# A change to a kernel

A Trainium2 kernel in raw Bass. Each change is traced through the code before it is run; then its result is given, and at the end why.

## The inputs

From the reference program:

~~~python
kernel_name = 'mk_sandwich_d1_jaxref_r8_a5c188'
~~~

The reference program's inputs, by name, type and shape:

~~~text
L0_attn_query: float32 [32, 256, 128]
L0_attn_Wq: float32 [128, 128]
L0_attn_Wk: float32 [128, 128]
L0_attn_Wv: float32 [128, 128]
L0_attn_Wo: float32 [128, 128]
L0_attn_bo: float32 [128]
L0_ffn_router_w: float32 [128, 8]
L0_ffn_router_b: float32 [8]
L0_ffn_w1: float32 [8, 128, 512]
L0_ffn_b1: float32 [8, 512]
L0_ffn_w2: float32 [8, 512, 128]
L0_ffn_b2: float32 [8, 128]
L0_ffn_ow1: float32 [128, 512]
L0_ffn_ob1: float32 [512]
L0_ffn_ow2: float32 [512, 128]
L0_ffn_ob2: float32 [128]
~~~

## The kernel

This version passes the check below. Parts that the changes do not touch are left out, as marked.

~~~python
from contextlib import ExitStack
import concourse.bass as bass
from concourse import mybir
F32 = mybir.dt.float32
F32R = mybir.dt.float32r
BF16 = mybir.dt.bfloat16
I32 = mybir.dt.int32
ALU = mybir.AluOpType
ACT = mybir.ActivationFunctionType
AX = mybir.AxisListType
B, T, D = 32, 256, 128
NH, DH = 16, 8
P = 128
TT = T // P
NT = B * TT
HG = 4
G = NH // HG
SLOT = 32
NE, CAP, HID = 8, 160, 512
HC = HID // P
N = B * T
SLOTS = NE * CAP
HALF = CAP // 2
NEG = -1.0e30
SM_SCALE = float(DH) ** -0.5
EPS = 1e-5
MAGIC = 1597463007.0
LAST = 2 * N
class Steps:
    def __init__(self, eng, sem, base):
        self.eng, self.sem, self.value = eng, sem, base
    def did(self, ins):
        ins.then_inc(self.sem, 1)
        self.value = self.value + 1
    def skip(self, n):
        self.eng.sem_inc(self.sem, n)
        self.value = self.value + n
    def wait(self, plain=None):
        self.eng.wait_ge(self.sem, self.value)
        if plain is not None:
            settle(self.eng, plain)
def rsqrt(nc, st, var, y, h, t, between=None):
    v = nc.vector
    other = between or (lambda k: None)
    st.did(v.tensor_scalar(h, var, EPS, None, ALU.add))
    other(0)
    st.wait()
    st.did(v.tensor_scalar(t.bitcast(I32), h.bitcast(I32), 1, None, ALU.arith_shift_right))
    other(1)
    st.wait()
    st.did(v.tensor_scalar(y.bitcast(I32), t.bitcast(I32), -1.0, MAGIC, ALU.mult, ALU.add))
    other(2)
    for k in range(3):
        st.wait()
        st.did(v.tensor_tensor(t, y, y, ALU.mult))
        other(3 * k + 3)
        st.wait()
        st.did(v.scalar_tensor_tensor(t, t, -0.5, h, ALU.mult, ALU.mult))
        other(3 * k + 4)
        st.wait()
        st.did(v.scalar_tensor_tensor(y, t, 1.5, y, ALU.add, ALU.mult))
        other(3 * k + 5)
    st.wait()
RSQRT_STEPS = 12
ROUTE = 26
CREDIT = 1
def settle(eng, passed):
    eng.sem_inc(passed, 1)
def wait(eng, sem, value):
    if isinstance(value, int) and value <= 0:
        return
    eng.wait_ge(sem, value)
def layer_kernel(nc, x, w_qkvo, bo, cos, sin, masks, eye, router_w, router_b, w1, b1, w2, b2,
                 ow1, ob1, ow2, ob2, tri, rank_table, tokens, idx_init, out, slot_tok, x1_dram):
    ctx = ExitStack()
    with ctx:
        phase1 = ExitStack()
        def sb(name, shape, dt=F32, held=ctx):
            return held.enter_context(nc.sbuf_tensor(name, shape, dt))
        def pb(name, shape, dt=F32):
            return ctx.enter_context(nc.psum_tensor(name, shape, dt))
        def sem(name):
            return ctx.enter_context(nc.semaphore(name))
        x_sb = sb("x_sb", [P, N])
# ... lines 85 to 87 left out
        bo_sb = sb("bo_sb", [P, D])
# ... lines 89 to 104 left out
        rank_c = sb("rank_c", [P, 2, NE])
        tok_id = sb("tok_id", [P, NT], I32)
        xn = sb("xn", [P, TT, D], held=phase1)
        ln_st = sb("ln_st", [P, 2 * TT, 6], held=phase1)
        ln_mv = sb("ln_mv", [P, 2 * TT, 2], held=phase1)
        ln_y = sb("ln_y", [P, 2 * TT], held=phase1)
        ln_h = sb("ln_h", [P, 2 * TT], held=phase1)
        ln_t = sb("ln_t", [P, 2 * TT], held=phase1)
        xnT = sb("xnT", [P, T], held=phase1)
        rope_c = sb("rope_c", [P, TT, 2 * NH, DH], held=phase1)
        rope_s = sb("rope_s", [P, TT, 2 * NH, DH], held=phase1)
# ... lines 116 to 124 left out
        NPB = 4
# ... lines 126 to 128 left out
        o_tok = sb("o_tok", [P, TT, NH, DH], held=phase1)
        o_tokT = sb("o_tokT", [P, T], held=phase1)
        at = sb("at", [P, TT, D], held=phase1)
        a_st = sb("a_st", [P, TT, 6], held=phase1)
        a_mv = sb("a_mv", [P, TT, 2], held=phase1)
        a_y = sb("a_y", [P, TT], held=phase1)
        a_h = sb("a_h", [P, TT], held=phase1)
        a_t = sb("a_t", [P, TT], held=phase1)
        xn2 = sb("xn2", [P, TT, D], held=phase1)
        xn2T_now = sb("xn2T_now", [P, T], held=phase1)
        phase1.close()
# ... lines 140 to 150 left out
        QUAD = 4
# ... lines 152 to 161 left out
        KT = NE * 2
# ... lines 163 to 171 left out
        NW = 4
# ... lines 173 to 180 left out
        ps_b = pb("ps_b", [P, 512])
        consts_in = sem("consts_in")
        x_first = sem("x_first")
        x_rest = sem("x_rest")
# ... lines 185 to 187 left out
        norms_step = sem("norms_step")
        xn_ready = sem("xn_ready")
        xn2_ready = sem("xn2_ready")
        xt_done = sem("xt_done")
# ... lines 192 to 215 left out
        otokT_done = sem("otokT_done")
        otokT_ready = sem("otokT_ready")
        y_done = sem("y_done")
        attn_step = sem("attn_step")
        xn2t_done = sem("xn2t_done")
        xn2T_ready = sem("xn2T_ready")
        xn2T_kept = sem("xn2T_kept")
        lg_psum = sem("lg_psum")
        lg_ready = sem("lg_ready")
        dve_passed = sem("dve_passed")
# ... lines 226 to 251 left out
        res_step = sem("res_step")
        res_ready = sem("res_ready")
        res_stored = sem("res_stored")
        NORMS = 4 * TT + RSQRT_STEPS
        ATT = 1 + 2 * TT + RSQRT_STEPS + TT + 1
        STEPS2 = NT // QUAD
        OVER = 1 + 2 * QUAD + RSQRT_STEPS + QUAD + 1
        YE = 3
# ... lines 260 to 263 left out
        def _(sp):
            xt = x.rearrange("(n p) d -> p n d", p=P)
            xs = x_sb[:].rearrange("p (n d) -> p n d", d=D)
            first = 3 * TT
            sp.dma_start(xs[:, 0:first, :], xt[:, 0:first, :]).then_inc(x_first, 16)
            for dst, src in ((w_sb[:], w_qkvo), (bo_sb[:], bo), (cos_sb[:], cos), (sin_sb[:], sin),
                             (mask_f[:], masks), (eye_f[:], eye), (rw_sb[:], router_w),
                             (rb_sb[:], router_b)):
                sp.dma_start(dst, src).then_inc(consts_in, 16)
            sp.dma_start(xs[:, first:, :], xt[:, first:, :]).then_inc(x_rest, 16)
            sp.dma_start(slot_tok, idx_init).then_inc(table_init, 16)
            for dst, src in ((ow1_sb[:], ow1), (ow2_sb[:], ow2.rearrange("(m p) d -> p m d", p=P)),
                             (ob1_sb[:], ob1), (ob2_sb[:], ob2), (b1_sb[:], b1), (b2_sb[:], b2),
                             (tri_f[:], tri), (rank_c[:], rank_table), (tok_id[:], tokens)):
                sp.dma_start(dst, src).then_inc(late_in, 16)
            sp.wait_ge(attn_step, ATT * B)
            sp.dma_start(x1_dram.rearrange("(n p) d -> p n d", p=P), xs).then_inc(x1_stored, 16)
            sp.wait_ge(lg_ready, B)
            sp.wait_ge(xn2T_kept, B)
            sp.dma_start(w2_sb[:], w2.rearrange("e (m p) d -> p e m d", p=P)).then_inc(w2_in, 16)
            for e in range(NW):
                sp.dma_start(w1_sb[e][:], w1[e]).then_inc(w1_in[e], 16)
            ot = out.rearrange("(n p) d -> p n d", p=P)
            with sp.Fori(0, STEPS2 // 2) as k:
                for par in range(2):
                    i = k * 2 + par
                    sp.wait_ge(over_step, OVER * (i + 1) + CREDIT)
                    sp.dma_start(ot[:, bass.ds(i * QUAD, QUAD), :], fin[par][:])\
                        .then_inc(out_stored[par], 16)
            for e in range(NW, NE):
                sp.wait_ge(he_done, HC * (e - NW + 1))
                sp.dma_start(w1_sb[e - NW][:], w1[e]).then_inc(w1_in[e - NW], 16)
        @block.vector
        def _(dve):
# ... lines 298 to 302 left out
            def rotary(b):
                dve.wait_ge(qkv_done, TT * (b + 1))
                wait(dve, rope_ready, b)
                qk = ps_w[:, :, 0:2 * D].rearrange("p t (h d) -> p t h d", d=DH)
                full = [P, TT, 2 * NH, DH]
                half = [P, TT, 2 * NH, DH // 2]
                h = DH // 2
                v.tensor_tensor(rope_c[:], qk, cos_sb[:].unsqueeze(2).broadcast_to(full), ALU.mult)
                v.tensor_tensor(rope_s[:, :, :, 0:h], qk[:, :, :, h:],
                                sin_sb[:, :, 0:h].unsqueeze(2).broadcast_to(half), ALU.mult)
                v.tensor_tensor(rope_s[:, :, :, h:], qk[:, :, :, 0:h],
                                sin_sb[:, :, h:].unsqueeze(2).broadcast_to(half),
                                ALU.mult).then_inc(rope_parts, 1)
            def spread_k(b, par, half):
                dve.wait_ge(kt_done, 2 * b + half + 1)
                q = slice(32 * (HG - 1), P)
                v.tensor_copy(k_diag[par][q, 2 * half:2 * half + 2, HG - 1, :],
                              ps_w[q, half].rearrange("p (g t) -> p g t", t=T)).then_inc(kdiag_dve, 1)
            def row_max(b, u):
                g, k = divmod(u, 3)
                dve.wait_ge(sa_done, 12 * b + u + 1)
                if k == 0:
                    o = neg_max[:, 0, HG * g:HG * g + HG]
                    i = ps_a[u % 2][:].rearrange("p (h k) -> p h k", h=HG)
                else:
                    o = neg_max[:, 1, HG * g + 2 * (k - 1):HG * g + 2 * k]
                    i = ps_a[u % 2][:].rearrange("p (h k) -> p h k", h=2)
                v.tensor_reduce(o, i, AX.X, ALU.max, negate=True).then_inc(max_done, 1)
            def shift(b, par, half):
                dve.wait_ge(max_done, 12 * b + 6 * half + 6)
                h = slice(NH // 2 * half, NH // 2 * (half + 1))
                st = Steps(dve, shift_step, 4 * b + 2 * half)
                st.did(v.tensor_copy(aug[par][:, :, h, 24], neg_max[:, :, h]))
                st.wait()
                st.did(v.tensor_tensor(aug[par][:, :, h, 25], neg_max[:, :, h],
                                       aug[par][:, :, h, 24].bitcast(F32), ALU.subtract))
            def divide(b, t):
                dve.wait_ge(otok_psum, 2 * b + t + 1)
                st = Steps(dve, norm_step, 4 * b + 2 * t)
                o = ps_b[:].rearrange("p (h s) -> p h s", s=SLOT)
                if t == 0:
                    wait(dve, otokT_done, b)
                st.did(v.reciprocal(rden[:], o[:, :, DH]))
                st.wait()
                st.did(v.tensor_tensor(o_tok[:, t], o[:, :, 0:DH],
                                       rden[:].unsqueeze(2).broadcast_to([P, NH, DH]), ALU.mult))
            def attn_norm(b, between):
                dve.wait_ge(y_done, b + 1)
                st = Steps(dve, attn_step, ATT * b)
                st.did(v.tensor_tensor(at[:], ps_b[:, 0:T].rearrange("p (t d) -> p t d", t=TT),
                                       bo_sb[:].unsqueeze(1).broadcast_to([P, TT, D]), ALU.add))
                st.wait(dve_passed)
                for t in range(TT):
                    st.did(v.bn_stats(out=a_st[:, t], in_=at[:, t]))
                st.wait(dve_passed)
                for t in range(TT):
                    st.did(v.bn_aggr(out=a_mv[:, t], in_=a_st[:, t]))
                st.wait()
                rsqrt(nc, st, a_mv[:, :, 1], a_y[:], a_h[:], a_t[:], between)
                for t in range(TT):
                    st.did(v.tensor_scalar(at[:, t], at[:, t], a_mv[:, t, 0:1], a_y[:, t:t + 1],
                                           ALU.subtract, ALU.mult))
                st.wait()
                row = x_sb[:, bass.ds(b * T, T)]
                st.did(v.tensor_tensor(row, row, at[:].rearrange("p t d -> p (t d)"), ALU.add))
            def in_norms(n, has):
                rows = [(c, n - 1, c, xn2) for c in range(TT) if has(n - 1)]
                rows += [(c + TT, n + 3, c, xn) for c in range(TT) if has(n + 3)]
                if not rows:
                    return
                tile = lambda b, t: x_sb[:, bass.ds(b * T + t * D, D)]
                if has(n - 1):
                    dve.wait_ge(attn_step, (n - 1) * ATT + ATT)
                if has(n + 3):
                    dve.wait_ge(x_first if isinstance(n, int) and n < 0 else x_rest, 16)
                settle(dve, dve_passed)
                st = Steps(dve, norms_step, (n + 3) * NORMS)
                for c, b, t, _ in rows:
                    st.did(v.bn_stats(out=ln_st[:, c], in_=tile(b, t)))
                st.wait(dve_passed)
                for c, b, t, _ in rows:
                    st.did(v.bn_aggr(out=ln_mv[:, c], in_=ln_st[:, c]))
                if len(rows) < 2 * TT:
                    st.skip(2 * TT)
                st.wait()
                cs = slice(rows[0][0], rows[-1][0] + 1)
                rsqrt(nc, st, ln_mv[:, cs, 1], ln_y[:, cs], ln_h[:, cs], ln_t[:, cs])
                if has(n - 1):
                    wait(dve, xn2t_done, n - 1)
                if has(n + 3):
                    wait(dve, xt_done, n + 3)
                for c, b, t, dst in rows:
                    last = v.tensor_scalar(dst[:, t], tile(b, t), ln_mv[:, c, 0:1], ln_y[:, c:c + 1],
                                           ALU.subtract, ALU.mult)
                    if t == TT - 1:
                        last.then_inc(xn2_ready if dst is xn2 else xn_ready, 1)
            def logits_out(b):
                dve.wait_ge(lg_psum, b + 1)
                v.tensor_tensor(logits[:, bass.ds(b * TT, TT), :],
                                ps_b[:, 0:TT * NE].rearrange("p (t e) -> p t e", e=NE),
                                rb_sb[:].unsqueeze(1).broadcast_to([P, TT, NE]),
                                ALU.add).then_inc(lg_ready, 1)
            def step(n, par, has):
                f1, f2, b2 = has(n + 2), has(n + 1), has(n - 1)
                def maxima(*units):
                    if f2:
                        for u in units:
                            row_max(n + 1, u)
                if f2:
                    spread_k(n + 1, 1 - par, 0)
                    spread_k(n + 1, 1 - par, 1)
                if has(n - 2):
                    logits_out(n - 2)
                if b2:
                    divide(n - 1, 0)
                maxima(0)
                if b2:
                    divide(n - 1, 1)
                maxima(1, 2, 3)
                if f1:
                    rotary(n + 2)
                maxima(4, 5)
                if f2:
                    shift(n + 1, 1 - par, 0)
                if b2:
                    attn_norm(n - 1, lambda k: maxima(k // 2 + 6) if k % 2 == 0 else None)
                else:
                    maxima(*range(6, 12))
                if f2:
                    shift(n + 1, 1 - par, 1)
                in_norms(n, has)
            steady(dve, step)
            dve.wait_ge(late_in, 16 * 9)
            dve.wait_ge(lg_ready, B)
            st = Steps(dve, route_step, 0)
            st.did(v.memset(ones_b[:], 1.0))
# ... lines 439 to 477 left out
            def layer_norm(st, src, dst, stats, mv, y, h, t, n):
                for k in range(n):
                    st.did(v.bn_stats(out=stats[:, k], in_=src[:, k]))
                st.wait(dve_passed)
                for k in range(n):
                    st.did(v.bn_aggr(out=mv[:, k], in_=stats[:, k]))
                st.wait()
                rsqrt(nc, st, mv[:, :, 1], y[:], h[:], t[:])
                for k in range(n):
                    st.did(v.tensor_scalar(dst[:, k], src[:, k], mv[:, k, 0:1], y[:, k:k + 1],
                                           ALU.subtract, ALU.mult))
# ... lines 489 to 548 left out
        def _(pool):
# ... lines 550 to 562 left out
            def sum_rope(b):
                pool.wait_ge(rope_parts, b + 1)
                wait(pool, hi_ready, b)
                wait(pool, aug_ready, b)
                gp.tensor_tensor(rope[:], rope_c[:], rope_s[:], ALU.add).then_inc(rope_ready, 1)
            def low_parts(b, par):
                pool.wait_ge(hi_ready, b + 1)
                a = aug[par]
                gp.tensor_tensor(a[:, :, 0:NH, 16:24], rope[:, :, 0:NH],
                                 a[:, :, 0:NH, 0:8].bitcast(F32), ALU.subtract)
                gp.tensor_tensor(a[:, :, NH:, 8:16], rope[:, :, NH:],
                                 a[:, :, NH:, 0:8].bitcast(F32), ALU.subtract)
                gp.memset(a[:, :, 0:NH, 24:26].bitcast(F32), 0.0).then_inc(aug_ready, 1)
            def keep_v(b, par):
                pool.wait_ge(vraw_ready, b + 1)
                wait(pool, pv_done, NH * (b - 1))
                settle(pool, pool_passed)
                gp.tensor_copy(v_aug[par][:, :, :, 0:DH], v_raw[:]).then_inc(vaug_ready, 1)
            def causal(b, j):
                J = NH * b + j
                pool.wait_ge(exp_done, J + 1)
                settle(pool, pool_passed)
                pr = probs[j % NPB]
                d = pr[:, 0:2 * P].rearrange("p (a q) -> p a q", a=2)
                gp.affine_select(out=d, in_=d, compare_op=ALU.is_ge, fill=zero, base=0,
                                 pattern=[[0, 2], [1, P]], channel_multiplier=-1)
                e = pr[:, 2 * P:3 * P]
                gp.affine_select(out=e, in_=e, compare_op=ALU.is_ge, fill=zero, base=-1,
                                 pattern=[[-1, P]], channel_multiplier=1).then_inc(sel_done, 1)
            def keep_xn2T(b):
                pool.wait_ge(xn2T_ready, b + 1)
                settle(pool, pool_passed)
                gp.tensor_copy(xn2T[:, bass.ds(b * T, T)], xn2T_now[:]).then_inc(xn2T_kept, 1)
            def step(n, par, has):
                for j in range(NH):
                    if has(n):
                        causal(n, j)
                    if has(n - 2) and j == 0:
                        keep_xn2T(n - 2)
                    if has(n + 1) and j == 3:
                        keep_v(n + 1, 1 - par)
                    if has(n + 2) and j == 8:
                        sum_rope(n + 2)
                    if has(n + 2) and j == 10:
                        low_parts(n + 2, par)
            steady(pool, step)
            pool.wait_ge(table_init, 16)
            pool.wait_ge(route_step, ROUTE)
            def scatter_lot(k2, par):
# ... lines 612 to 620 left out
                for c in range(QUAD):
                    gp.indirect_dma_start(
                        out=slot_tok, out_offset=bass.IndirectOffsetOnAxis(ap=lot_slot[par][:, c:c + 1], axis=0),
                        in_=lot_tok[par][:, c:c + 1], in_offset=None, bounds_check=SLOTS - 1,
                        oob_is_err=False).then_inc(scattered[par], 16)
            for par in range(2):
                scatter_lot(0, par)
# ... lines 628 to 654 left out
        def _(act):
            s = nc.scalar
            def evict_xnT(b):
                act.wait_ge(xt_done, b + 1)
                wait(act, qkv_done, TT * b)
                s.copy(xnT[:], ps_w[:, 0, 0:T]).then_inc(xnT_ready, 1)
            def evict_v(b):
                act.wait_ge(rope_parts, b + 1)
                wait(act, vaug_ready, b)
                s.copy(v_raw[:], ps_w[:, :, 2 * D:3 * D].rearrange("p t (h d) -> p t h d", d=DH))\
                    .then_inc(vraw_ready, 1)
            def high_parts(b, par):
                act.wait_ge(rope_ready, b + 1)
                a = aug[par]
                s.copy(a[:, :, :, 0:8], rope[:])
                s.copy(a[:, :, 0:NH, 8:16], rope[:, :, 0:NH])
                s.copy(a[:, :, NH:, 16:24], rope[:, :, NH:]).then_inc(hi_ready, 1)
            def spread_k(b, par, half, c):
                act.wait_ge(kt_done, 2 * b + half + 1)
                q = slice(32 * c, 32 * c + 32)
                last = s.copy(k_diag[par][q, 2 * half:2 * half + 2, c, :],
                              ps_w[q, half].rearrange("p (g t) -> p g t", t=T))
                if c == HG - 2:
                    last.then_inc(kdiag_act, 1)
            def evict_q(b, half, dst, shifted, ready):
                act.wait_ge(qt_done, 4 * b + 2 * shifted + half + 1)
                s.copy(dst[:, 2 * half:2 * half + 2, :],
                       ps_w[:, half].rearrange("p (g t) -> p g t", t=T)).then_inc(ready, 1)
            def exps(b, j):
                J = NH * b + j
                act.wait_ge(s_done, J + 1)
                wait(act, pv_done, J - NPB + 1)
                s.activation(probs[j % NPB][:], ps_s[j % 2][:, P:4 * P], ACT.Exp,
                             scale=SM_SCALE).then_inc(exp_done, 1)
            def evict_oT(b, g):
                act.wait_ge(pv_done, NH * b + HG * (g + 1))
                s.copy(oT[:, g, :], ps_o[:, 0:T]).then_inc(oT_ready, 1)
            def evict_otokT(b):
                act.wait_ge(otokT_done, b + 1)
                s.copy(o_tokT[:], ps_b[:, 0:T]).then_inc(otokT_ready, 1)
            def evict_xn2T(b):
                act.wait_ge(xn2t_done, b + 1)
                wait(act, xn2T_kept, b)
                s.copy(xn2T_now[:], ps_b[:, 0:T]).then_inc(xn2T_ready, 1)
            def step(n, par, has):
                spread = {0: ((0, 0), (0, 1)), 1: ((0, 2), (1, 0)), 2: ((1, 1),), 3: ((1, 2),)}
                f1, f2, b2 = has(n + 2), has(n + 1), has(n - 1)
                for j in range(NH):
                    if has(n):
                        exps(n, j)
                    if b2 and j == 2:
                        evict_oT(n - 1, 3)
                    if f2 and j == 3:
                        evict_q(n + 1, 0, qT_max, 0, qtmax_ready)
                    if f2:
                        for half, c in spread.get(j, ()):
                            spread_k(n + 1, 1 - par, half, c)
                    if f1 and j == 4:
                        evict_xnT(n + 2)
                    if f2 and j == 5:
                        evict_q(n + 1, 1, qT_max, 0, qtmax_ready)
                    if b2 and j == 5:
                        evict_otokT(n - 1)
                    if has(n) and j in (6, 10, 14):
                        evict_oT(n, (j - 6) // 4)
                    if f1 and j == 8:
                        evict_v(n + 2)
                    if f1 and j == 9:
                        high_parts(n + 2, par)
                    if f2 and j == 11:
                        evict_q(n + 1, 0, qT[1 - par], 1, qT_ready)
                if f2:
                    evict_q(n + 1, 1, qT[1 - par], 1, qT_ready)
                if b2:
                    evict_xn2T(n - 1)
            act.wait_ge(ones_ready, 1)
            steady(act, step)
            act.wait_ge(late_in, 16 * 9)
# ... lines 733 to 754 left out
        def _(pe):
# ... lines 756 to 758 left out
            def xn_T(b):
                pe.wait_ge(xn_ready, b + 1)
                wait(pe, qtmax_ready, 2 * b - 1)
                for t in range(TT):
                    last = tr(ps_w[:, 0, t * P:(t + 1) * P], xn[:, t], eye_f[:])
                last.then_inc(xt_done, 1)
            def qkv(b, t):
                if t == 0:
                    pe.wait_ge(xnT_ready, b + 1)
                else:
                    wait(pe, qtmax_ready, 2 * b)
                mm(ps_w[:, t, 0:3 * D], xnT[:, t * P:(t + 1) * P], w_sb[:, 0:3 * D])\
                    .then_inc(qkv_done, 1)
            def aug_T(par, first, half):
                for g in (2 * half, 2 * half + 1):
                    for t in range(TT):
                        last = tr(w_flat[:, g * T + t * P:g * T + t * P + P].bitcast(F32R),
                                  aug[par][:, t, first + HG * g:first + HG * g + HG, :]
                                  .rearrange("p h s -> p (h s)"), eye_r[:])
                return last
            def k_T(b, par, half):
                pe.wait_ge(aug_ready, b + 1)
                wait(pe, qT_ready, 2 * b - 1 + half)
                aug_T(par, NH, half).then_inc(kt_done, 1)
            def q_T(b, par, half, shifted):
                if shifted:
                    pe.wait_ge(shift_step, 4 * b + 2 * half + 2)
                    after = b + 2 if not isinstance(b, int) else min(b + 2, B)
                    pe.wait_ge(rope_parts, after)
                    pe.wait_ge(vraw_ready, after)
                else:
                    pe.wait_ge(kdiag_act, 2 * b + half + 1)
                    pe.wait_ge(kdiag_dve, 2 * b + half + 1)
                aug_T(par, 0, half).then_inc(qt_done, 1)
            def max_scores(b, par, u):
                g, k = divmod(u, 3)
                if u in (0, 6):
                    pe.wait_ge(qtmax_ready, 2 * b + 1 + u // 6)
                wait(pe, max_done, 12 * b + u - 1)
                bank = ps_a[u % 2][:]
                if k == 0:
                    keys = k_diag[par][:, g, :, 0:P]
                    q = qT_max[:, g, 0:P]
                else:
                    keys = k_diag[par][:, g, 2 * (k - 1):2 * k, :]
                    q = qT_max[:, g, P:T]
                mm(bank, eye_b[:], mask_sb[:, min(k, 1), :], start=True, stop=False)
                mm(bank, q, keys, start=False, stop=True).then_inc(sa_done, 1)
            def scores(b, par, j):
                J = NH * b + j
                g, c = divmod(j, HG)
                if j in (0, NH // 2):
                    pe.wait_ge(qT_ready, 2 * b + 1 + j // (NH // 2))
                wait(pe, exp_done, J - 1)
                bank = ps_s[j % 2]
                mm(bank[:, 0:T], k_diag[par][:, g, c, P:T], qT[par][:, g, :])
                mm(bank[:, T:2 * T], k_diag[par][:, g, c, 0:P], qT[par][:, g, :])\
                    .then_inc(s_done, 1)
            def values(b, par, j):
                J = NH * b + j
                g, c = divmod(j, HG)
                if j == 0:
                    pe.wait_ge(vaug_ready, b + 1)
                pe.wait_ge(sel_done, J + 1)
                if c == 0:
                    wait(pe, oT_ready, G * b + g)
                pr = probs[j % NPB]
                q = slice(32 * c, 32 * c + 32)
                mm(ps_o[q, 0:T], v_aug[par][:, 0, j, :], pr[:, P:3 * P], start=True, stop=False,
                   tile_position=(0, 32 * c))
                mm(ps_o[q, P:T], v_aug[par][:, 1, j, :], pr[:, 0:P], start=False, stop=True,
                   tile_position=(0, 32 * c)).then_inc(pv_done, 1)
            def o_T(b, t):
                if t == 0:
                    pe.wait_ge(oT_ready, G * b + G)
                    wait(pe, lg_ready, b)
                else:
                    pe.wait_ge(norm_step, 4 * b + 2)
                for g in range(G):
                    last = tr(ps_b[:, g * P:(g + 1) * P], oT[:, g, t * P:(t + 1) * P], eye_f[:])
                last.then_inc(otok_psum, 1)
            def otok_T(b):
                pe.wait_ge(norm_step, 4 * b + 4)
                for t in range(TT):
                    last = tr(ps_b[:, t * P:(t + 1) * P],
                              o_tok[:, t].rearrange("p h d -> p (h d)"), eye_f[:])
                last.then_inc(otokT_done, 1)
            def project(b):
                pe.wait_ge(otokT_ready, b + 1)
                for t in range(TT):
                    last = mm(ps_b[:, t * P:(t + 1) * P], o_tokT[:, t * P:(t + 1) * P],
                              w_sb[:, 3 * D:4 * D])
                last.then_inc(y_done, 1)
            def xn2_T(b):
                pe.wait_ge(xn2_ready, b + 1)
                for t in range(TT):
                    last = tr(ps_b[:, t * P:(t + 1) * P], xn2[:, t], eye_f[:])
                last.then_inc(xn2t_done, 1)
            def route(b):
                pe.wait_ge(xn2T_ready, b + 1)
                for t in range(TT):
                    last = mm(ps_b[:, t * NE:(t + 1) * NE], xn2T_now[:, t * P:(t + 1) * P], rw_sb[:])
                last.then_inc(lg_psum, 1)
            def step(n, par, has):
                units = {4: (0, 1), 5: (2,), 6: (3,), 7: (4, 5), 8: (6,), 9: (7,), 10: (8,), 11: (9,),
                         12: (10,), 13: (11,)}
                f1, f2, b2 = has(n + 2), has(n + 1), has(n - 1)
                for j in range(NH):
                    if has(n):
                        scores(n, par, j)
                    if f2 and j == 0:
                        k_T(n + 1, 1 - par, 0)
                        k_T(n + 1, 1 - par, 1)
                    if j >= 3 and has(n):
                        values(n, par, j - 3)
                    if j < 3 and b2:
                        values(n - 1, 1 - par, j + 13)
                    if has(n - 2) and j == 1:
                        route(n - 2)
                    if f2 and j == 2:
                        q_T(n + 1, 1 - par, 0, False)
                    if b2 and j in (3, 4):
                        o_T(n - 1, j - 3)
                    if f2:
                        for u in units.get(j, ()):
                            max_scores(n + 1, 1 - par, u)
                    if f1 and j == 4:
                        xn_T(n + 2)
                    if b2 and j == 5:
                        otok_T(n - 1)
                    if f2 and j == 5:
                        q_T(n + 1, 1 - par, 1, False)
                    if f1 and j in (5, 6):
                        qkv(n + 2, j - 5)
                    if b2 and j == 7:
                        project(n - 1)
                    if f2 and j == 10:
                        q_T(n + 1, 1 - par, 0, True)
                if f2:
                    q_T(n + 1, 1 - par, 1, True)
                if b2:
                    xn2_T(n - 1)
            pe.wait_ge(consts_ready, 1)
            pe.wait_ge(ones_ready, 1)
            steady(pe, step)
            def hidden(i):
                for m in range(HC):
                    wait(pe, hid_ready, i * HC + m - HC + 1)
                    mm(h_bank[m], ow1_sb[:, m * P:(m + 1) * P], xn2T[:, bass.ds(i * QUAD * P, QUAD * P)])\
                        .then_inc(h_done, 1)
            pe.sem_inc(yov_done, 2)
            def over(i, par):
                pe.wait_ge(hid_ready, i * HC + HC)
                if not isinstance(i, int) or i >= 2:
                    pe.wait_ge(over_step, (i - 2) * OVER + 1 + CREDIT)
                for c in range(QUAD):
                    for m in range(HC):
                        last = mm(y_bank[par][:, c * D:(c + 1) * D], hid[par][:, m, c * P:(c + 1) * P],
                                  ow2_sb[:, m, :], start=(m == 0), stop=(m == HC - 1))
                last.then_inc(yov_done, 1)
            pe.wait_ge(late_in, 16 * 9)
            pe.wait_ge(xn2T_kept, B)
# ... lines 921 to 947 left out
            def expert_hidden(k, c):
                e = k * NW + c
                pe.wait_ge(w1_in[c], k * 16 + 16)
                for m in range(HC):
                    pe.wait_ge(hid_e_ready, e * HC + m - HC + 1 + HC)
                    mm(h_bank[m][:, 0:CAP], w1_sb[c][:, m * P:(m + 1) * P],
                       xgT[:, bass.ds(e * CAP, CAP)]).then_inc(he_done, 1)
            def expert_out(k, c):
                e = k * NW + c
                pe.wait_ge(hid_e_ready, e * HC + HC + HC)
                pe.wait_ge(ye_read, e * YE - 2 * YE + 1 + 2 * YE)
                for t in range(2):
                    for m in range(HC):
                        last = mm(y_bank[c % 2][0:HALF, t * D:(t + 1) * D],
                                  hid_e[c % 2][:, m, t * HALF:(t + 1) * HALF],
                                  w2_sb[:, bass.ds(e, 1), m, :],
                                  start=(m == 0), stop=(m == HC - 1))
                last.then_inc(ye_done, 1)
            with pe.Fori(0, NE // NW) as k:
                for c in range(NW):
# ... lines 968 to 971 left out
def steady(eng, step):
    def edge(n):
        step(n, n % 2, lambda b: 0 <= b < B)
    for n in range(-3, 3):
        edge(n)
    with eng.Fori(0, (B - 6) // 2) as i:
        for k in (3, 4):
            step(i * 2 + k, k % 2, lambda b: True)
    for n in range(B - 3, B + 2):
        edge(n)
_INS = ("x", "w_qkvo", "bo", "cos", "sin", "masks", "eye", "router_w", "router_b", "w1", "b1", "w2",
        "b2", "ow1", "ob1", "ow2", "ob2", "tri", "rank_table", "tokens", "idx_init")
def shape_tables(np):
# ... lines 985 to 993 left out
    masks = np.stack([np.tile(causal, (1, HG)), np.tile(window, (1, 2))], 1).astype(np.float32)
# ... lines 995 to 1001 left out
def kernel(**inputs):
# ... lines 1003 to 1006 left out
    rows = lambda v, n=P: np.ascontiguousarray(np.broadcast_to(v[None], (n, *v.shape)))
# ... lines 1008 to 1023 left out
    for name in _INS:
        arr = np.ascontiguousarray(data[name])
        dram[f"in_{name}"] = arr
        args.append(nc.dram_tensor(f"in_{name}", arr.shape, mybir.dt.from_np(arr.dtype), kind="ExternalInput").ap())
    out = nc.dram_tensor("out_x", (N, D), F32, kind="ExternalOutput").ap()
    slot_tok = nc.dram_tensor("slot_tok", (SLOTS, 1), I32, kind="Internal").ap()
    x1_dram = nc.dram_tensor("x1_dram", (N, D), F32, kind="Internal").ap()
# ... lines 1031 to 1034 left out
~~~

## The check

Each version is built for the chip and then run in the instruction-level simulator with its race detector on. The run must end, and the outputs must be finite and agree with the reference within bounds. A version can fail by a data race, a semaphore race, a deadlock, NaN or inf, wrong values, a read of memory that it has not written, or a refusal by the build. The simulator fills memory that was never written with NaN and refuses most reads of bytes that still belong to an earlier tile.

## Change 1, to the kernel above

~~~diff
--- before.py
+++ after.py
@@ -20,6 +20,7 @@
 HC = HID // P
 N = B * T
 SLOTS = NE * CAP
+LNS = 3 * TT
 HALF = CAP // 2
 NEG = -1.0e30
 SM_SCALE = float(DH) ** -0.5
@@ -105,11 +106,11 @@
         rank_c = sb("rank_c", [P, 2, NE])
         tok_id = sb("tok_id", [P, NT], I32)
         xn = sb("xn", [P, TT, D], held=phase1)
-        ln_st = sb("ln_st", [P, 2 * TT, 6], held=phase1)
-        ln_mv = sb("ln_mv", [P, 2 * TT, 2], held=phase1)
-        ln_y = sb("ln_y", [P, 2 * TT], held=phase1)
-        ln_h = sb("ln_h", [P, 2 * TT], held=phase1)
-        ln_t = sb("ln_t", [P, 2 * TT], held=phase1)
+        ln_st = sb("ln_st", [P, LNS, 6], held=phase1)
+        ln_mv = sb("ln_mv", [P, LNS, 2], held=phase1)
+        ln_y = sb("ln_y", [P, LNS], held=phase1)
+        ln_h = sb("ln_h", [P, LNS], held=phase1)
+        ln_t = sb("ln_t", [P, LNS], held=phase1)
         xnT = sb("xnT", [P, T], held=phase1)
         rope_c = sb("rope_c", [P, TT, 2 * NH, DH], held=phase1)
         rope_s = sb("rope_s", [P, TT, 2 * NH, DH], held=phase1)
@@ -129,11 +130,6 @@
         o_tok = sb("o_tok", [P, TT, NH, DH], held=phase1)
         o_tokT = sb("o_tokT", [P, T], held=phase1)
         at = sb("at", [P, TT, D], held=phase1)
-        a_st = sb("a_st", [P, TT, 6], held=phase1)
-        a_mv = sb("a_mv", [P, TT, 2], held=phase1)
-        a_y = sb("a_y", [P, TT], held=phase1)
-        a_h = sb("a_h", [P, TT], held=phase1)
-        a_t = sb("a_t", [P, TT], held=phase1)
         xn2 = sb("xn2", [P, TT, D], held=phase1)
         xn2T_now = sb("xn2T_now", [P, T], held=phase1)
         phase1.close()
@@ -216,7 +212,8 @@
         otokT_done = sem("otokT_done")
         otokT_ready = sem("otokT_ready")
         y_done = sem("y_done")
-        attn_step = sem("attn_step")
+        at_ready = sem("at_ready")
+        x1_ready = sem("x1_ready")
         xn2t_done = sem("xn2t_done")
         xn2T_ready = sem("xn2T_ready")
         xn2T_kept = sem("xn2T_kept")
@@ -252,8 +249,7 @@
         res_step = sem("res_step")
         res_ready = sem("res_ready")
         res_stored = sem("res_stored")
-        NORMS = 4 * TT + RSQRT_STEPS
-        ATT = 1 + 2 * TT + RSQRT_STEPS + TT + 1
+        NORMS = 2 * LNS + RSQRT_STEPS + TT
         STEPS2 = NT // QUAD
         OVER = 1 + 2 * QUAD + RSQRT_STEPS + QUAD + 1
         YE = 3
@@ -276,7 +272,7 @@
                              (ob1_sb[:], ob1), (ob2_sb[:], ob2), (b1_sb[:], b1), (b2_sb[:], b2),
                              (tri_f[:], tri), (rank_c[:], rank_table), (tok_id[:], tokens)):
                 sp.dma_start(dst, src).then_inc(late_in, 16)
-            sp.wait_ge(attn_step, ATT * B)
+            sp.wait_ge(x1_ready, B)
             sp.dma_start(x1_dram.rearrange("(n p) d -> p n d", p=P), xs).then_inc(x1_stored, 16)
             sp.wait_ge(lg_ready, B)
             sp.wait_ge(xn2T_kept, B)
@@ -346,56 +342,61 @@
                 st.wait()
                 st.did(v.tensor_tensor(o_tok[:, t], o[:, :, 0:DH],
                                        rden[:].unsqueeze(2).broadcast_to([P, NH, DH]), ALU.mult))
-            def attn_norm(b, between):
+            def attn_out(b):
                 dve.wait_ge(y_done, b + 1)
-                st = Steps(dve, attn_step, ATT * b)
-                st.did(v.tensor_tensor(at[:], ps_b[:, 0:T].rearrange("p (t d) -> p t d", t=TT),
-                                       bo_sb[:].unsqueeze(1).broadcast_to([P, TT, D]), ALU.add))
+                wait(dve, x1_ready, b)
+                v.tensor_tensor(at[:], ps_b[:, 0:T].rearrange("p (t d) -> p t d", t=TT),
+                                bo_sb[:].unsqueeze(1).broadcast_to([P, TT, D]), ALU.add)\
+                    .then_inc(at_ready, 1)
+            def norms(n, has, after_stats, between):
+                tile = lambda b: lambda t: x_sb[:, bass.ds(b * T + t * D, D)]
+                parts = [(0, n + 2, tile(n + 2), xn), (1, n - 2, lambda t: at[:, t], at),
+                         (2, n - 3, tile(n - 3), xn2)]
+                parts = [p for p in parts if has(p[1])]
+                if not parts:
+                    after_stats()
+                    for k in range(RSQRT_STEPS):
+                        between(k)
+                    return
+                st = Steps(dve, norms_step, (n + 2) * NORMS)
+                for q, b, src, dst in parts:
+                    if q == 0:
+                        dve.wait_ge(x_first if isinstance(n, int) and n < 1 else x_rest, 16)
+                    else:
+                        dve.wait_ge(at_ready if q == 1 else x1_ready, b + 1)
+                        settle(dve, dve_passed)
+                    for t in range(TT):
+                        st.did(v.bn_stats(out=ln_st[:, q * TT + t], in_=src(t)))
+                after_stats()
                 st.wait(dve_passed)
-                for t in range(TT):
-                    st.did(v.bn_stats(out=a_st[:, t], in_=at[:, t]))
-                st.wait(dve_passed)
-                for t in range(TT):
-                    st.did(v.bn_aggr(out=a_mv[:, t], in_=a_st[:, t]))
+                for q, b, src, dst in parts:
+                    for t in range(TT):
+                        st.did(v.bn_aggr(out=ln_mv[:, q * TT + t], in_=ln_st[:, q * TT + t]))
+                if len(parts) < 3:
+                    st.skip(2 * TT * (3 - len(parts)))
                 st.wait()
-                rsqrt(nc, st, a_mv[:, :, 1], a_y[:], a_h[:], a_t[:], between)
-                for t in range(TT):
-                    st.did(v.tensor_scalar(at[:, t], at[:, t], a_mv[:, t, 0:1], a_y[:, t:t + 1],
-                                           ALU.subtract, ALU.mult))
-                st.wait()
-                row = x_sb[:, bass.ds(b * T, T)]
-                st.did(v.tensor_tensor(row, row, at[:].rearrange("p t d -> p (t d)"), ALU.add))
-            def in_norms(n, has):
-                rows = [(c, n - 1, c, xn2) for c in range(TT) if has(n - 1)]
-                rows += [(c + TT, n + 3, c, xn) for c in range(TT) if has(n + 3)]
-                if not rows:
-                    return
-                tile = lambda b, t: x_sb[:, bass.ds(b * T + t * D, D)]
-                if has(n - 1):
-                    dve.wait_ge(attn_step, (n - 1) * ATT + ATT)
-                if has(n + 3):
-                    dve.wait_ge(x_first if isinstance(n, int) and n < 0 else x_rest, 16)
-                settle(dve, dve_passed)
-                st = Steps(dve, norms_step, (n + 3) * NORMS)
-                for c, b, t, _ in rows:
-                    st.did(v.bn_stats(out=ln_st[:, c], in_=tile(b, t)))
-                st.wait(dve_passed)
-                for c, b, t, _ in rows:
-                    st.did(v.bn_aggr(out=ln_mv[:, c], in_=ln_st[:, c]))
-                if len(rows) < 2 * TT:
-                    st.skip(2 * TT)
-                st.wait()
-                cs = slice(rows[0][0], rows[-1][0] + 1)
-                rsqrt(nc, st, ln_mv[:, cs, 1], ln_y[:, cs], ln_h[:, cs], ln_t[:, cs])
-                if has(n - 1):
-                    wait(dve, xn2t_done, n - 1)
-                if has(n + 3):
-                    wait(dve, xt_done, n + 3)
-                for c, b, t, dst in rows:
-                    last = v.tensor_scalar(dst[:, t], tile(b, t), ln_mv[:, c, 0:1], ln_y[:, c:c + 1],
-                                           ALU.subtract, ALU.mult)
-                    if t == TT - 1:
-                        last.then_inc(xn2_ready if dst is xn2 else xn_ready, 1)
+                cs = slice(parts[0][0] * TT, parts[-1][0] * TT + TT)
+                rsqrt(nc, st, ln_mv[:, cs, 1], ln_y[:, cs], ln_h[:, cs], ln_t[:, cs], between)
+                for q, b, src, dst in parts:
+                    if q == 0:
+                        wait(dve, xt_done, b)
+                    if q == 2:
+                        wait(dve, xn2t_done, b)
+                    for t in range(TT):
+                        c = q * TT + t
+                        ins = v.tensor_scalar(dst[:, t], src(t), ln_mv[:, c, 0:1], ln_y[:, c:c + 1],
+                                              ALU.subtract, ALU.mult)
+                        if q == 1:
+                            st.did(ins)
+                    if q != 1:
+                        ins.then_inc(xn_ready if q == 0 else xn2_ready, 1)
+                if has(n - 2):
+                    st.wait()
+                    row = x_sb[:, bass.ds((n - 2) * T, T)]
+                    v.tensor_tensor(row, row, at[:].rearrange("p t d -> p (t d)"), ALU.add)\
+                        .then_inc(x1_ready, 1)
+                else:
+                    st.skip(TT)
             def logits_out(b):
                 dve.wait_ge(lg_psum, b + 1)
                 v.tensor_tensor(logits[:, bass.ds(b * TT, TT), :],
@@ -408,29 +409,35 @@
                     if f2:
                         for u in units:
                             row_max(n + 1, u)
-                if f2:
-                    spread_k(n + 1, 1 - par, 0)
-                    spread_k(n + 1, 1 - par, 1)
-                if has(n - 2):
-                    logits_out(n - 2)
-                if b2:
-                    divide(n - 1, 0)
-                maxima(0)
+                def after_stats():
+                    if f2:
+                        spread_k(n + 1, 1 - par, 0)
+                def between(k):
+                    if f2 and k == 0:
+                        spread_k(n + 1, 1 - par, 1)
+                    if k in (7, 10):
+                        maxima((k - 7) // 3)
+                    if b2 and k == 8:
+                        divide(n - 1, 0)
+                norms(n, has, after_stats, between)
+                maxima(2)
                 if b2:
                     divide(n - 1, 1)
-                maxima(1, 2, 3)
+                maxima(3, 4)
                 if f1:
                     rotary(n + 2)
-                maxima(4, 5)
+                maxima(5)
                 if f2:
                     shift(n + 1, 1 - par, 0)
+                maxima(6)
                 if b2:
-                    attn_norm(n - 1, lambda k: maxima(k // 2 + 6) if k % 2 == 0 else None)
-                else:
-                    maxima(*range(6, 12))
+                    attn_out(n - 1)
+                maxima(7, 8, 9, 10)
+                if has(n - 3):
+                    logits_out(n - 3)
+                maxima(11)
                 if f2:
                     shift(n + 1, 1 - par, 1)
-                in_norms(n, has)
             steady(dve, step)
             dve.wait_ge(late_in, 16 * 9)
             dve.wait_ge(lg_ready, B)
@@ -597,13 +604,13 @@
                 for j in range(NH):
                     if has(n):
                         causal(n, j)
-                    if has(n - 2) and j == 0:
-                        keep_xn2T(n - 2)
+                    if has(n - 3) and j == 13:
+                        keep_xn2T(n - 3)
                     if has(n + 1) and j == 3:
                         keep_v(n + 1, 1 - par)
-                    if has(n + 2) and j == 8:
+                    if has(n + 2) and j == 10:
                         sum_rope(n + 2)
-                    if has(n + 2) and j == 10:
+                    if has(n + 2) and j == 12:
                         low_parts(n + 2, par)
             steady(pool, step)
             pool.wait_ge(table_init, 16)
@@ -697,7 +704,7 @@
                 wait(act, xn2T_kept, b)
                 s.copy(xn2T_now[:], ps_b[:, 0:T]).then_inc(xn2T_ready, 1)
             def step(n, par, has):
-                spread = {0: ((0, 0), (0, 1)), 1: ((0, 2), (1, 0)), 2: ((1, 1),), 3: ((1, 2),)}
+                spread = {0: ((0, 0), (0, 1)), 1: ((0, 2),), 2: ((1, 0), (1, 1)), 3: ((1, 2),)}
                 f1, f2, b2 = has(n + 2), has(n + 1), has(n - 1)
                 for j in range(NH):
                     if has(n):
@@ -709,24 +716,24 @@
                     if f2:
                         for half, c in spread.get(j, ()):
                             spread_k(n + 1, 1 - par, half, c)
-                    if f1 and j == 4:
-                        evict_xnT(n + 2)
                     if f2 and j == 5:
                         evict_q(n + 1, 1, qT_max, 0, qtmax_ready)
-                    if b2 and j == 5:
-                        evict_otokT(n - 1)
+                    if f1 and j == 6:
+                        evict_xnT(n + 2)
                     if has(n) and j in (6, 10, 14):
                         evict_oT(n, (j - 6) // 4)
-                    if f1 and j == 8:
+                    if b2 and j == 8:
+                        evict_otokT(n - 1)
+                    if f1 and j == 9:
                         evict_v(n + 2)
-                    if f1 and j == 9:
+                    if f1 and j == 11:
                         high_parts(n + 2, par)
-                    if f2 and j == 11:
+                    if f2 and j == 12:
                         evict_q(n + 1, 0, qT[1 - par], 1, qT_ready)
+                    if has(n - 3) and j == 12:
+                        evict_xn2T(n - 3)
                 if f2:
                     evict_q(n + 1, 1, qT[1 - par], 1, qT_ready)
-                if b2:
-                    evict_xn2T(n - 1)
             act.wait_ge(ones_ready, 1)
             steady(act, step)
             act.wait_ge(late_in, 16 * 9)
@@ -831,7 +838,7 @@
             def o_T(b, t):
                 if t == 0:
                     pe.wait_ge(oT_ready, G * b + G)
-                    wait(pe, lg_ready, b)
+                    wait(pe, lg_ready, b - 1)
                 else:
                     pe.wait_ge(norm_step, 4 * b + 2)
                 for g in range(G):
@@ -851,6 +858,7 @@
                 last.then_inc(y_done, 1)
             def xn2_T(b):
                 pe.wait_ge(xn2_ready, b + 1)
+                pe.wait_ge(at_ready, min(b + 3, B) if isinstance(b, int) else b + 3)
                 for t in range(TT):
                     last = tr(ps_b[:, t * P:(t + 1) * P], xn2[:, t], eye_f[:])
                 last.then_inc(xn2t_done, 1)
@@ -860,44 +868,39 @@
                     last = mm(ps_b[:, t * NE:(t + 1) * NE], xn2T_now[:, t * P:(t + 1) * P], rw_sb[:])
                 last.then_inc(lg_psum, 1)
             def step(n, par, has):
-                units = {4: (0, 1), 5: (2,), 6: (3,), 7: (4, 5), 8: (6,), 9: (7,), 10: (8,), 11: (9,),
-                         12: (10,), 13: (11,)}
                 f1, f2, b2 = has(n + 2), has(n + 1), has(n - 1)
                 for j in range(NH):
                     if has(n):
                         scores(n, par, j)
-                    if f2 and j == 0:
-                        k_T(n + 1, 1 - par, 0)
-                        k_T(n + 1, 1 - par, 1)
+                    if b2 and j in (3, 5):
+                        o_T(n - 1, (j - 3) // 2)
                     if j >= 3 and has(n):
                         values(n, par, j - 3)
                     if j < 3 and b2:
                         values(n - 1, 1 - par, j + 13)
-                    if has(n - 2) and j == 1:
-                        route(n - 2)
-                    if f2 and j == 2:
-                        q_T(n + 1, 1 - par, 0, False)
-                    if b2 and j in (3, 4):
-                        o_T(n - 1, j - 3)
-                    if f2:
-                        for u in units.get(j, ()):
+                    if f2 and j in (0, 1):
+                        k_T(n + 1, 1 - par, j)
+                    if f2 and j in (2, 4):
+                        q_T(n + 1, 1 - par, (j - 2) // 2, False)
+                    if f2 and j >= 3:
+                        for u in ((j - 3,) if j < 15 else ()):
                             max_scores(n + 1, 1 - par, u)
-                    if f1 and j == 4:
+                    if f1 and j == 6:
                         xn_T(n + 2)
-                    if b2 and j == 5:
+                    if f1 and j in (7, 8):
+                        qkv(n + 2, j - 7)
+                    if b2 and j == 7:
                         otok_T(n - 1)
-                    if f2 and j == 5:
-                        q_T(n + 1, 1 - par, 1, False)
-                    if f1 and j in (5, 6):
-                        qkv(n + 2, j - 5)
-                    if b2 and j == 7:
+                    if b2 and j == 9:
                         project(n - 1)
-                    if f2 and j == 10:
+                    if f2 and j == 11:
                         q_T(n + 1, 1 - par, 0, True)
+                    if has(n - 3) and j == 11:
+                        xn2_T(n - 3)
+                    if has(n - 3) and j == 13:
+                        route(n - 3)
                 if f2:
                     q_T(n + 1, 1 - par, 1, True)
-                if b2:
-                    xn2_T(n - 1)
             pe.wait_ge(consts_ready, 1)
             pe.wait_ge(ones_ready, 1)
             steady(pe, step)
@@ -972,12 +975,12 @@
 def steady(eng, step):
     def edge(n):
         step(n, n % 2, lambda b: 0 <= b < B)
-    for n in range(-3, 3):
+    for n in range(-2, 3):
         edge(n)
     with eng.Fori(0, (B - 6) // 2) as i:
         for k in (3, 4):
             step(i * 2 + k, k % 2, lambda b: True)
-    for n in range(B - 3, B + 2):
+    for n in range(B - 3, B + 3):
         edge(n)
 _INS = ("x", "w_qkvo", "bo", "cos", "sin", "masks", "eye", "router_w", "router_b", "w1", "b1", "w2",
         "b2", "ow1", "ob1", "ow2", "ob2", "tri", "rank_table", "tokens", "idx_init")
~~~

### Trace

1. Hunks in order.
- `LNS = 3 * TT` = 6 is added.
- `ln_st`, `ln_mv`, `ln_y`, `ln_h`, `ln_t` grow from 4 to 6 columns; `a_st`, `a_mv`, `a_y`, `a_h`, `a_t` go.
- Semaphore `attn_step` goes; `at_ready` and `x1_ready` come. `NORMS` is redefined and `ATT` goes. SP waits `x1_ready >= B`.
- DVE: `attn_norm` and `in_norms` become `attn_out` and `norms`, with callbacks `after_stats` and `between`. `step` is reordered and `logits_out` moves to batch n-3.
- Pool: `keep_xn2T(n-3)` at j 13, `sum_rope` at 10, `low_parts` at 12.
- ACT: new places for `spread_k`, `evict_xnT`, `evict_otokT`, `evict_v`, `high_parts`, `evict_q`; `evict_xn2T(n-3)` at j 12.
- PE: `o_T` waits `lg_ready` at b-1; `xn2_T` gains an `at_ready` wait; `o_T` sits at j 3 and 5, `xn2_T(n-3)` at 11, `route(n-3)` at 13, others shift.
- `steady` runs n from -2 to B+2 = 34.

2. Does the step count of `norms` agree with `NORMS`? `2 * LNS + RSQRT_STEPS + TT` = 12 + 12 + 2 = 26. With all parts: 6 `bn_stats`, 6 `bn_aggr`, 12 in `rsqrt`, 2 scaled rows of q 1, giving 26. At n = -2 only q 0 is present: 2 + 2 + `skip(8)` + 12 + `skip(2)` = 26. At n = 2 (q 0 and 1): 4 + 4 + 4 + 12 + 2 = 26. At n = 34 (q 2 only): 2 + 2 + 8 + 12 + 2 = 26. Bases `(n + 2) * NORMS` follow on from 0. `parts` is never empty and never {0, 2}, so `cs` spans only columns filled by `bn_aggr`: 0:2, 0:4, 0:6, 2:6 at n = 30, and 4:6 at n = 34. The counts hold.

3. Are the statistics guarded? Every `bn_aggr` follows `st.wait(dve_passed)`, which covers all stats increments. `ln_mv` is read after the following `st.wait()`. For q 0 the wait on `x_first` or `x_rest` is followed directly by `bn_stats`, without `settle`. `settle` only increments `dve_passed`, which no printed line waits for, so no data dependency is lost. `x_first` covers batches 0 to 2 (3*TT tiles); n < 1 reads at most batch 2. From n = 1 `x_rest` is used. Closed.

4. Is `at` safe? `attn_out(n-1)` writes it after `wait(dve, x1_ready, b)` with b = n-1, the residual add of batch n-2 inside `norms` of the same step. `norms` in step n waits `at_ready >= n-1`, given by `attn_out(n-2)` in step n-1. The add reads `at` after `st.wait()` over q 1's scaling. SP's `x1_ready >= B` is met by `norms` at n = 33. Closed.

5. Can DVE's early `divide` block PE? In step n DVE issues `spread_k(..., 0)` before the statistics wait, `spread_k(..., 1)` at k 0, `maxima(0)` at k 7 and `divide(n-1, 0)` at k 8. PE needs `kdiag_dve` for half 0 at j 2, then issues `o_T(n-1, 0)` at j 3, then `max_scores` 0. Neither needs `divide`. `q_T` half 1 at j 4 needs `spread_k` half 1, already issued. `o_T(n-1, 1)` at j 5 needs `norm_step` 4b+2, from `divide(n-1, 0)`. `max_scores` 2 at j 5 needs `max_done` for unit 0, issued at k 7. These waits have no cycle.

6. Is `ps_w` still guarded? `xn_T(n+2)` at j 6 writes half 0 after `qtmax_ready >= 2n+3`, the eviction of half 0 of batch n+1. `qkv(n+2, 1)` waits for 2n+4, the eviction of half 1. The shifted `q_T` at j 11 waits `rope_parts` and `vraw_ready` at n+3; `rotary(n+2)` needs only earlier DVE work plus `qkv`, and `evict_v` at ACT j 9 precedes its consumers. No overlap appears.

7. Who guards `ps_b` against `o_T`'s next write? At n = 2, `o_T(1, 0)` has `lg_ready` target 0, which `wait` drops. The last reader is `attn_out(0)` from step 1. In step 2 `norms` waits `at_ready >= 1` and then issues `spread_k`, whose `kdiag_dve` PE waits for in `q_T` at j 2, before `o_T` at j 3. So that write is ordered.

8. Does the new target `wait(pe, lg_ready, b - 1)` fit the new places of `route` and `logits_out`? `logits_out(k)` raises `lg_ready` to k+1, after `dve.wait_ge(lg_psum, b + 1)`, and `lg_psum` comes from `route(k)`. In step n, `o_T(n-1, 0)` at j 3 has b = n-1, so it waits for n-2. Value n-2 needs `logits_out(n-3)`, hence `route(n-3)`. PE issues `route(n-3)` at j 13 of the same step n, ten positions behind the wait. By the end of step n-1 only `route(n-4)` has been issued, which gives at most n-3. The target is one too high.

9. By hand at n = 3, the first trip of the `Fori` with i = 0, k = 3: `o_T(2, 0)` has target 2-1 = 1. The expression is a register value there, so `wait` emits it. `lg_ready` is 0: `logits_out` first runs for batch 0 under `has(n - 3)` at n = 3, and it needs `route(0)`, which sits at j 13 of PE's step 3. PE is held at j 3, so `route(0)` is never reached. The old code avoided this: target b = n-1 needed `logits_out(n-2)`, whose `route(n-2)` was at j 1 of step n, before `o_T` at j 3.

10. Could another increment release it? The only printed increment of `lg_ready` is in `logits_out`. DVE itself stops in `norms(3)` at `divide(2, 0)`, waiting for `otok_psum` 2*2+0+1 = 5, which `o_T(2, 0)` would supply. The waits in front of PE are in its own stream. The Trainium skill states that matmuls start and complete in program order, so `route` cannot overtake. The left-out lines of `kernel` are not guessed at; an extra credit would also have loosened the old `ps_b` guard.

11. Later places, briefly. `xn2_T(n-3)` at j 11 waits `at_ready >= n`, given by `attn_out(n-1)` after `project` at j 9, so it orders correctly. `route(n-3)` follows `evict_xn2T` at ACT j 12; `keep_xn2T(n-3)` follows on Pool at j 13. The tail's `min(b + 3, B)` is consistent. These places lie beyond the stop.

12. Weighing: the early steps n = -2 to 2 show no unordered access. The wait at n = 3 is unsatisfiable on every schedule, with PE waiting for a semaphore that needs its own later instruction. The forecast is a deadlock in the first loop trip of `steady`.

Verdict before the run: it deadlocks (chance of passing: 3 in 100).

### Result

The version deadlocked.

~~~text
DeadlockException: Deadlock detected!
simulate(): machine quiescent with 14 timeline(s) still parked — deadlock:
  Core 0: PE waits for DVE, DVE waits for PE.
  The program has branches, so an instruction said to be still to come may never run.
  Core 0: PE is stuck at I-4760 (Matmult, kernel.py:845): lg_ready (Sem143) is 0 and must be >= 1. DVE I-746 (TensorTensor, kernel.py:402) would add 1, but comes 61 instructions after I-624, where DVE is stuck; 7 more instructions would add to it.
  Core 0: DVE is stuck at I-624 (TensorReduce, kernel.py:326): sa_done (Sem122) is 48 and must be >= 49. PE I-4778 (Matmult, kernel.py:813) would add 1, but comes 10 instructions after I-4760, where PE is stuck; 47 more instructions would add to it.
  Core 0: PL is stuck at I-2338 (EventSemaphore, just before kernel.py:594): exp_done (Sem128) is 52 and must be >= 53. ACT I-3304 (Activation, kernel.py:694) adds 1 on each pass of its loop, and ACT is stuck in that loop at I-3361; 79 more instructions would add to 
~~~

## Trying a fix

Steps 8 and 9 found this fault: PE at kernel.py:845 needs `lg_ready` 1 while it is 0; DVE waits for `sa_done` 49 from PE. The repair must guard the last `ps_b` reader that can already run, `logits_out(n - 4)`, whose count is `b - 2`.

~~~diff
--- before.py
+++ after.py
@@ -839,5 +839,5 @@
                 if t == 0:
                     pe.wait_ge(oT_ready, G * b + G)
-                    wait(pe, lg_ready, b - 1)
+                    wait(pe, lg_ready, b - 2)
                 else:
                     pe.wait_ge(norm_step, 4 * b + 2)
~~~

With b = n-1, the target n-3 is the value that `logits_out(n-4)` leaves in step n-1, so PE no longer needs its own later `route(n-3)`, and the last logits read still precedes the overwrite. At n = 3 the target is 0. The projected rows stay guarded by `at_ready` in `xn2_T`. The risk is a second fault in the moved steady-state places or the tail, which never ran; the traced waits there look closed. Chance of passing: 88 in 100.

The patched version passed the check.

The check passed, so the deadlock is gone and the logits read keeps its guard; the patched version was not run on a chip. The patch cures the fault and gives up no part of the change. The forecast says "The projected rows stay guarded by `at_ready` in `xn2_T`". For `o_T(1, 0)` and `o_T(2, 0)` no `xn2_T` has run yet; there `kdiag_dve`, raised after `attn_out` in DVE's order, is the guard.

## Why change 1 failed

The deciding rule comes from the code: a wait cannot need a later instruction of its own stream. Before the change `route(n - 2)` at j 1 stood ahead of the wait in `o_T`. A chip would hang too: the Trainium skill's page on debugging hangs names an unsatisfiable set of semaphore waits as a cause, and its PSUM page has matmuls start in program order.

The trace in hindsight. The forecast was right, and by the real cause: steps 8 and 9 decided it. Step 10 is false where it says "DVE itself stops in `norms(3)` at `divide(2, 0)`, waiting for `otok_psum`". DVE stops one callback earlier, at k 7 in `row_max(4, 0)`, waiting for `sa_done`. Step 10 also rested partly on left-out lines for the absence of another increment of `lg_ready`; the reported value 0 settles that doubt. Step 6 is inexact where it says that `rotary(n+2)` needs only earlier DVE work plus `qkv`: its line `wait(dve, rope_ready, b)` also needs Pool's `sum_rope(n+1)`, which Pool issues in step n-1, so the conclusion of that step stands. The trace named no second fault, and the patched version's pass fits its closings of the `ps_w`, `ps_b` and `at` hazards.

To carry over. When a software pipeline moves a stage to a later step or slot, recompute each guard that counts that stage's completions. Check that nothing on which the needed increment depends, directly or through another engine, comes after the wait in the waiting engine's own stream.
